# A change to a kernel

A Trainium2 kernel in Tile. Each change is traced through the code before it is run; then its result is given, and at the end why.

## The inputs

From the reference program:

~~~python
kernel_name = 'mk_seq_preln_d2_jaxref_r8_fac3f7'
~~~

The reference program's inputs, by name, type and shape:

~~~text
L0_attn_x: float32 [4, 1024, 128]
L0_attn_wq: float32 [128, 128]
L0_attn_bq: float32 [128]
L0_attn_wk: float32 [128, 128]
L0_attn_bk: float32 [128]
L0_attn_wv: float32 [128, 128]
L0_attn_bv: float32 [128]
L0_attn_wo: float32 [128, 128]
L0_attn_bo: float32 [128]
L0_attn_gamma: float32 [128]
L0_attn_beta: float32 [128]
L0_ffn_w1_w: float32 [512, 128]
L0_ffn_w1_s: float32 [512]
L0_ffn_w2_w: float32 [512, 128]
L0_ffn_w2_s: float32 [512]
L0_ffn_h1_w: float32 [512, 512]
L0_ffn_h1_s: float32 [512]
L0_ffn_h2_w: float32 [512, 512]
L0_ffn_h2_s: float32 [512]
L0_ffn_w3_w: float32 [128, 512]
L0_ffn_w3_s: float32 [128]
L1_attn_Wq: float32 [128, 128]
L1_attn_Wk: float32 [128, 128]
L1_attn_Wv: float32 [128, 128]
L1_attn_Wg: float32 [128, 128]
L1_attn_Wgk1: float32 [128, 16]
L1_attn_Wgk2: float32 [16, 128]
L1_attn_bgk2: float32 [128]
L1_attn_g_norm_w: float32 [16]
L1_attn_Wo: float32 [128, 128]
L1_ffn_W1: float32 [128, 32]
L1_ffn_b1: float32 [32]
L1_ffn_W2: float32 [32, 8]
L1_ffn_b2: float32 [8]
L1_ffn_Wa: float32 [8, 128, 512]
L1_ffn_Wb: float32 [8, 512, 128]
~~~

## The kernel

This version passes the check below.

~~~python
import math
from collections import deque
from contextlib import ExitStack
import concourse.bass as bass
import concourse.tile as tile
from concourse import mybir
from concourse.masks import make_identity
F32 = mybir.dt.float32
F32R = mybir.dt.float32r
I32 = mybir.dt.int32
AF = mybir.ActivationFunctionType
ALU = mybir.AluOpType
AX = mybir.AxisListType
PSUM = bass.MemoryType.PSUM
P = 128
B, S, E = 4, 1024, 128
NT = B * S // P
TPB = S // P
EPS = 1e-5
class Block:
    def __init__(self, ctx: ExitStack, tc: tile.TileContext, ins, out):
        self.tc, self.nc, self.ins, self.out = tc, tc.nc, ins, out
        nc = self.nc
        self.const = ctx.enter_context(tc.tile_pool(name="const", bufs=1))
        self.xs = self.ctile([P, NT, E], "xs")
        self.ident = self.ctile([P, P], "ident")
        make_identity(nc, self.ident)
        self.mhalf = self.ctile([P, 16], "mhalf")
        nc.gpsimd.memset(self.mhalf, -0.5)
    def ctile(self, shape, name, dtype=F32):
        return self.const.tile(shape, dtype, name=name, tag=name)
    def load_x(self, x):
        src = x.rearrange("b s e -> (b s) e").rearrange("(n p) e -> p n e", p=P)
        h = TPB // 2
        for n in range(0, NT, h):
            self.nc.sync.dma_start(self.xs[:, n : n + h, :], src[:, n : n + h, :])
    def row_bcast(self, src, name):
        t = self.ctile([P, src.shape[0]], name)
        self.nc.sync.dma_start(t, src.partition_broadcast(P))
        return t
    def load(self, src, name):
        t = self.ctile(list(src.shape), name)
        self.nc.sync.dma_start(t, src)
        return t
    def load_later_weights(self):
        nc, ins = self.nc, self.ins
        self.ffn0_w, self.ffn0_s = {}, {}
        for name in ("w1", "w2", "h1", "h2", "w3"):
            w = ins[f"L0_ffn_{name}_w"]
            self.ffn0_w[name] = t = self.ctile([P, w.shape[0] // P, w.shape[1]], f"{name}_nat")
            nc.sync.dma_start(t, w.rearrange("(c p) i -> p c i", p=P))
            with nc.allow_non_contiguous_dma(reason="at most 512 words"):
                self.ffn0_s[name] = self.load(
                    ins[f"L0_ffn_{name}_s"].rearrange("(c p) -> p c", p=P), f"{name}_s"
                )
        self.gla_w = {
            name: self.load(ins[f"L1_attn_{name}"], f"g{name}")
            for name in ("Wq", "Wk", "Wv", "Wg", "Wgk1", "Wgk2")
        }
        heads = 8
        wo = ins["L1_attn_Wo"].rearrange("(h j) e -> j h e", h=heads)
        self.gla_w["Wo"] = t = self.ctile([P, E], "gWo")
        for j in range(wo.shape[0]):
            nc.sync.dma_start(t[j * heads : (j + 1) * heads, :], wo[j])
        self.gla_w["bgk2"] = self.load(ins["L1_attn_bgk2"].unsqueeze(1), "gbgk2")
        self.gla_w["g_norm_w"] = self.row_bcast(ins["L1_attn_g_norm_w"], "gg_norm_w")
        self.moe_w = {
            "W1": self.load(ins["L1_ffn_W1"], "mW1"),
            "b1": self.load(ins["L1_ffn_b1"].unsqueeze(1), "mb1"),
            "W2": self.load(ins["L1_ffn_W2"], "mW2"),
            "b2": self.row_bcast(ins["L1_ffn_b2"], "mb2"),
        }
    def norm_stats(self, pool, src, n):
        nc = self.nc
        st = pool.tile([P, n, 6], F32, name="ln_st", tag=f"ln_st{n}")
        mv = pool.tile([P, n, 2], F32, name="ln_mv", tag=f"ln_mv{n}")
        rs = pool.tile([P, n], F32, name="ln_rs", tag=f"ln_rs{n}")
        for i in range(n):
            nc.vector.bn_stats(st[:, i, :], src[:, i, :])
        for i in range(n):
            nc.vector.bn_aggr(mv[:, i, :], st[:, i, :])
        nc.vector.tensor_scalar(rs, mv[:, :, 1], EPS, None, ALU.add)
        nc.gpsimd.tensor_tensor(rs, rs, self.mhalf[:, :n], ALU.pow)
        return mv, rs
    def norm_apply(self, dst, src, mv, rs, i):
        self.nc.vector.tensor_scalar(
            dst, src, mv[:, i, 0:1], rs[:, i : i + 1], ALU.subtract, ALU.mult
        )
    def attention(self):
        tc, nc, ins, xs, ident = self.tc, self.nc, self.ins, self.xs, self.ident
        NC, D, T = 16, 8, 64
        NSET = 2
        NT2 = 4
        KH = 512
        scale = 1.0 / math.sqrt(D)
        with ExitStack() as ctx:
            cp = ctx.enter_context(tc.tile_pool(name="a_const", bufs=1))
            batchp = ctx.enter_context(tc.tile_pool(name="a_batch", bufs=2))
            work = ctx.enter_context(tc.tile_pool(name="a_work", bufs=2))
            expp = ctx.enter_context(tc.tile_pool(name="a_exp", bufs=5))
            ps_big = ctx.enter_context(tc.tile_pool(name="a_psb", bufs=3, space=PSUM))
            ps_acc = ctx.enter_context(tc.tile_pool(name="a_psa", bufs=1, space=PSUM))
            ps_misc = ctx.enter_context(tc.tile_pool(name="a_psm", bufs=1, space=PSUM))
            def ct(shape, name, dtype=F32):
                return cp.tile(shape, dtype, name=name, tag=name)
            wpad = {}
            for key in ("wq", "wk"):
                nat = ct([P, NC, D], f"{key}_nat")
                nc.sync.dma_start(nat, ins[f"L0_attn_{key}"].rearrange("i (c d) -> i c d", d=D))
                wp = ct([P, NC, 4, D], f"{key}_pad")
                nc.vector.tensor_copy(wp, nat.unsqueeze(2).to_broadcast([P, NC, 4, D]))
                wpad[key] = wp.rearrange("p c r d -> p c (r d)")
            b4 = {"wq": ct([P, NC], "bq4"), "wk": ct([P, NC], "bk4")}
            for key, bkey in (("wq", "bq"), ("wk", "bk")):
                src = ins[f"L0_attn_{bkey}"].rearrange("(c d) -> d c", d=D)
                with nc.allow_non_contiguous_dma(reason="128 words"):
                    for j in range(16):
                        nc.scalar.dma_start(b4[key][D * j : D * j + D, :], src)
            take, sign = {}, {}
            for key, m in (("wq", D), ("wk", 2 * D)):
                take[key], sign[key] = ct([P, 1], f"{key}_take"), ct([P, 1], f"{key}_sign")
                nc.vector.tensor_reduce(
                    take[key],
                    ident.rearrange("p (g h m) -> p g h m", h=2, m=m)[:, :, 1, :],
                    AX.XY,
                    ALU.add,
                )
                nc.vector.tensor_scalar(sign[key], take[key], -2.0, 1.0, ALU.mult, ALU.add)
            ones = ct([P, P], "a_ones", F32R)
            nc.vector.tensor_scalar(ones, ident, 0.0, 1.0, ALU.mult, ALU.add)
            wv = ct([P, 8, 2, D], "wv")
            nc.sync.dma_start(
                wv, ins["L0_attn_wv"].rearrange("i (h l d) -> i h l d", l=2, d=D)
            )
            wo = ct([P, E], "wo")
            nc.sync.dma_start(wo, ins["L0_attn_wo"])
            bvb = ct([P, 8, D], "bvb")
            bsrc = ins["L0_attn_bv"].rearrange("(h l d) -> l h d", l=2, d=D)
            for cl in range(2):
                nc.scalar.dma_start(
                    bvb[cl * T : (cl + 1) * T], bsrc[cl].partition_broadcast(T)
                )
            bo_b, gamma_b, beta_b = (
                self.row_bcast(ins[f"L0_attn_{k}"], f"{k}_b") for k in ("bo", "gamma", "beta")
            )
            self.load_later_weights()
            vaug = [ct([P, 8, 8, 32], f"vaug{i}") for i in range(2)]
            mxpad = [ct([P, 4, P], f"mxpad{i}") for i in range(2)]
            for t in vaug:
                nc.gpsimd.memset(t, 1.0)
            for t in mxpad:
                nc.gpsimd.memset(t, 0.0)
            def misc():
                return ps_misc.tile([P, 512], F32, name="misc", tag="misc")
            def prepare(hf):
                bt = {}
                for key in ("q", "k"):
                    bt[key] = batchp.tile([P, NSET, NC, T], F32R, name=f"{key}{hf}", tag=key)
                bt["v"] = vaug[hf % 2]
                bt["xnb"] = batchp.tile([P, NT2, E], F32, name=f"xnb{hf}", tag="xnb")
                xn = batchp.tile([P, NT2, E], F32, name=f"xn{hf}", tag="xn", bufs=1)
                xnT = batchp.tile([P, NT2 * P], F32, name=f"xnT{hf}", tag="xnT", bufs=1)
                x_h = xs[:, hf * NT2 : (hf + 1) * NT2, :]
                got = {}
                def stats():
                    got["ln"] = self.norm_stats(work, x_h, NT2)
                def apply():
                    for n in range(NT2):
                        self.norm_apply(xn[:, n, :], x_h[:, n, :], *got["ln"], n)
                    nc.gpsimd.tensor_tensor(
                        bt["xnb"], xn, bo_b.unsqueeze(1).to_broadcast([P, NT2, E]), ALU.add
                    )
                def turn():
                    ps = misc()
                    for n in range(NT2):
                        nc.tensor.transpose(ps[:, n * P : (n + 1) * P], xn[:, n, :], ident)
                    nc.scalar.copy(xnT, ps)
                def project(key, c0):
                    ps = misc()
                    ps3 = ps.rearrange("p (c n) -> p c n", c=4)
                    xj = xnT.rearrange("p (i j t) -> p j i t", j=4, t=T)
                    for cc in range(4):
                        for j in range(4):
                            nc.tensor.matmul(
                                ps3[32 * j : 32 * j + 32, cc, :],
                                wpad[key][:, c0 + cc, :],
                                xj[:, j],
                                start=True,
                                stop=True,
                            )
                    raw = work.tile([P, 4, NSET, T], F32, name="raw", tag="raw")
                    nc.vector.tensor_tensor(
                        raw,
                        ps3.rearrange("p c (i t) -> p c i t", t=T),
                        b4[key][:, c0 : c0 + 4].unsqueeze(2).unsqueeze(3)
                        .to_broadcast([P, 4, NSET, T]),
                        ALU.add,
                    )
                    hi = work.tile([P, 4, NSET, T], F32R, name="hi", tag="hi")
                    nc.vector.tensor_scalar(hi, raw, sign[key], None, ALU.mult)
                    nc.gpsimd.tensor_scalar(raw, raw, take[key], None, ALU.mult)
                    nc.gpsimd.tensor_tensor(
                        bt[key[1]][:, :, c0 : c0 + 4, :].rearrange("p i c t -> p c i t"),
                        hi.bitcast(F32),
                        raw,
                        ALU.add,
                    )
                def values():
                    ps = misc()
                    ps3 = ps.rearrange("p (g n) -> p g n", g=8)
                    for g in range(8):
                        for cl in range(2):
                            nc.tensor.matmul(
                                ps3[cl * T : (cl + 1) * T, g, :],
                                xnT[:, g * T : (g + 1) * T],
                                wv[:, :, cl, :],
                                start=True,
                                stop=True,
                            )
                    nc.vector.tensor_tensor(
                        bt["v"][:, :, :, 0:D],
                        ps3.rearrange("p g (c d) -> p g c d", d=D),
                        bvb.unsqueeze(1).to_broadcast([P, 8, 8, D]),
                        ALU.add,
                    )
                todo = [(0, stats), (0, apply), (1, turn)]
                for k in ("wq", "wk"):
                    todo += [(1, lambda k=k, c=c: project(k, c)) for c in range(0, NC, 4)]
                todo += [(1, values)]
                return bt, todo
            def maxima(s, bt, i):
                mTs[s] = mT = work.tile([P, NC * T], F32R, name="mT", tag="mT")
                qf = bt["q"][:, i].rearrange("p c t -> p (c t)")
                kf = bt["k"][:, i].rearrange("p c t -> p (c t)")
                nm = work.tile([P, 2, 8, 4], F32, name="nm", tag="nm")
                def step(n, jp):
                    ch, kh = n // 2, n % 2
                    ps = ps_big.tile([P, 2, KH], F32, name="mx", tag="big")
                    for jj in range(2):
                        j = 2 * jp + jj
                        nc.tensor.matmul(
                            ps[:, jj, :],
                            qf[32 * j : 32 * j + 32, ch * P : (ch + 1) * P],
                            kf[32 * j : 32 * j + 32, kh * KH : (kh + 1) * KH],
                            start=True,
                            stop=True,
                        )
                    nc.vector.tensor_reduce(
                        nm[:, kh, ch, 2 * jp : 2 * jp + 2], ps, AX.X, ALU.max, negate=True
                    )
                def place(h):
                    mp = mxpad[h]
                    def turn():
                        ps = misc()
                        for c in range(4):
                            nc.tensor.transpose(ps[:, c * P : (c + 1) * P], mp[:, c, :], ident)
                        nc.scalar.copy(mT[:, h * KH : (h + 1) * KH], ps)
                    sl = slice(4 * h, 4 * h + 4)
                    least = work.tile([P, 4, 4], F32, name="least", tag="least")
                    nc.vector.tensor_tensor(least, nm[:, 0, sl, :], nm[:, 1, sl, :], ALU.min)
                    hi = work.tile([P, 4, 4], F32R, name="mhi", tag="mhi")
                    nc.vector.tensor_copy(hi, least)
                    mp4 = mp.rearrange("p c (j r) -> p c j r", r=32)
                    nc.gpsimd.tensor_copy(mp4[:, :, :, 0], hi.bitcast(F32))
                    nc.gpsimd.tensor_tensor(
                        mp4[:, :, :, 1], least, hi.bitcast(F32), ALU.subtract
                    )
                    after.append((1, turn))
                for n in range(16):
                    for jp in (1, 0):
                        step(n, jp)
                        yield
                    if n % 8 == 7:
                        after.append((0, lambda h=n // 8: place(h)))
            def finish(hf, i, qh, oacc, ctok, xnb):
                got = {}
                def evacuate():
                    got["o"] = work.tile([P, KH], F32, name="o", tag="o", bufs=1)
                    nc.scalar.copy(got["o"], oacc)
                def normalize():
                    ps = misc()
                    for c in range(4):
                        nc.tensor.transpose(
                            ps[:, c * P : (c + 1) * P], got["o"][:, c * P : (c + 1) * P], ident
                        )
                    ps4 = ps.rearrange("p (c j r) -> p c j r", c=4, r=32)
                    rc = work.tile([P, 4, 4], F32, name="rc", tag="rc")
                    nc.vector.reciprocal(rc, ps4[:, :, :, D])
                    cv = ctok.rearrange("p h (q c l d) -> p q l c h d", q=2, l=2, d=D)
                    for cl in range(2):
                        rows = slice(cl * T, (cl + 1) * T)
                        for jl in range(2):
                            nc.vector.tensor_tensor(
                                cv[jl * T : (jl + 1) * T, qh, cl],
                                ps4[rows, :, jl::2, 0:D],
                                rc[rows, :, jl::2].unsqueeze(3).to_broadcast([T, 4, 2, D]),
                                ALU.mult,
                            )
                def project():
                    ps = misc()
                    for h in range(2):
                        nc.tensor.transpose(ps[:, h * P : (h + 1) * P], ctok[:, h, :], ident)
                    ctxT = work.tile([P, 2 * P], F32, name="ctxT", tag="ctxT")
                    nc.scalar.copy(ctxT, ps[:, : 2 * P])
                    got["cT"] = ctxT
                def output():
                    ps = misc()
                    for h in range(2):
                        nc.tensor.matmul(
                            ps[:, h * E : (h + 1) * E],
                            got["cT"][:, h * P : (h + 1) * P],
                            wo,
                            start=True,
                            stop=True,
                        )
                    y = work.tile([P, 2, E], F32, name="y", tag="y")
                    nc.vector.tensor_tensor(
                        y,
                        ps[:, : 2 * E].rearrange("p (h e) -> p h e", h=2),
                        xnb[:, 2 * i : 2 * i + 2, :],
                        ALU.add,
                    )
                    got["y"] = y
                    got["ln"] = self.norm_stats(work, y, 2)
                def residual():
                    y = got["y"]
                    z = work.tile([P, 2, E], F32, name="z", tag="z")
                    for h in range(2):
                        self.norm_apply(z[:, h, :], y[:, h, :], *got["ln"], h)
                    n0 = hf * NT2 + 2 * i
                    xt = xs[:, n0 : n0 + 2, :]
                    def row(t):
                        return t.unsqueeze(1).to_broadcast([P, 2, E])
                    nc.gpsimd.tensor_tensor(z, z, row(gamma_b), ALU.mult)
                    nc.gpsimd.tensor_tensor(z, z, row(beta_b), ALU.add)
                    nc.gpsimd.tensor_tensor(xt, xt, z, ALU.add)
                evacuate()
                after.append((1, normalize))
                if qh:
                    after.extend([(1, project), (1, output), (0, residual)])
            def weighted(pend):
                for j in range(4):
                    nc.tensor.matmul(
                        pend["oacc"][32 * j : 32 * j + 32, :],
                        pend["v"][:, j, pend["ch"], :],
                        pend["p"][j // 2][:, j % 2, :],
                        start=pend["ch"] == 0,
                        stop=pend["ch"] == 7,
                    )
                if pend["ch"] == 7:
                    pend["finish"]()
            n_half = NT // NT2
            sets = [(hf, i) for hf in range(n_half) for i in range(NSET)]
            after = deque()
            ahead = deque()
            mTs = {}
            halves = {}
            LEAD = 10
            def all_maxima():
                for s, (hf, i) in enumerate(sets):
                    while i == 0 and ahead:
                        ahead.popleft()[1]()
                    yield from maxima(s, halves[hf], i)
            halves[0], todo = prepare(0)
            for _, f in todo:
                f()
            follow = all_maxima()
            manual = tc.manual_schedule(engines={mybir.EngineType.PE})
            manual.__enter__()
            for _ in range(LEAD):
                for jp in range(2):
                    next(follow)
                while after:
                    after.popleft()[1]()
            def others():
                for queue in (after, ahead):
                    if queue:
                        banks, f = queue.popleft()
                        f()
                        if banks:
                            return
            pend = None
            for s, (hf, i) in enumerate(sets):
                cur = halves[hf]
                if i == 0 and hf + 1 < n_half:
                    halves[hf + 1], todo = prepare(hf + 1)
                    ahead.extend(todo)
                qf = cur["q"][:, i].rearrange("p c t -> p (c t)")
                kf = cur["k"][:, i].rearrange("p c t -> p (c t)")
                ctok = work.tile([P, 2, E], F32, name="ctok", tag="ctok")
                for qh in range(2):
                    oacc = ps_acc.tile([P, KH], F32, name="oacc", tag="oacc")
                    for ch in range(8):
                        mT = mTs[s]
                        pt = []
                        for jp in range(2):
                            ps = ps_big.tile([P, 2, KH], F32, name="sc", tag="big")
                            for jj in range(2):
                                rows = slice(32 * (2 * jp + jj), 32 * (2 * jp + jj) + 32)
                                nc.tensor.matmul(
                                    ps[:, jj, :],
                                    kf[rows, ch * P : (ch + 1) * P],
                                    qf[rows, qh * KH : (qh + 1) * KH],
                                    start=True,
                                    stop=False,
                                )
                            for jj in range(2):
                                rows = slice(32 * (2 * jp + jj), 32 * (2 * jp + jj) + 32)
                                nc.tensor.matmul(
                                    ps[:, jj, :],
                                    ones[rows, :],
                                    mT[rows, qh * KH : (qh + 1) * KH],
                                    start=False,
                                    stop=True,
                                )
                            pr = expp.tile([P, 2, KH], F32, name="pr", tag="pr")
                            nc.scalar.activation(pr, ps, AF.Exp, scale=scale)
                            pt.append(pr)
                            next(follow, None)
                            if jp:
                                if pend:
                                    weighted(pend)
                            else:
                                others()
                        pend = dict(
                            oacc=oacc, v=cur["v"][:, 4 * i : 4 * i + 4], ch=ch, p=pt,
                            finish=(lambda a=(hf, i, qh, oacc, ctok, cur["xnb"]): finish(*a))
                            if ch == 7 else None,
                        )
            manual.__exit__(None, None, None)
            weighted(pend)
            while after:
                after.popleft()[1]()
    def turned_norm(self, pool, ps_pool, src, tag, n, keep=None):
        nc = self.nc
        mv, rs = self.norm_stats(pool, src, n)
        xn = keep
        if xn is None:
            xn = pool.tile([P, n, E], F32, name=f"{tag}n", tag=f"{tag}n")
        out = pool.tile([P, n * P], F32, name=f"{tag}T", tag=f"{tag}T")
        for h in range(0, n, 4):
            ps = ps_pool.tile([P, 512], F32, name=f"{tag}ps", tag="turn")
            for k in range(4):
                self.norm_apply(xn[:, h + k, :], src[:, h + k, :], mv, rs, h + k)
                nc.tensor.transpose(ps[:, k * P : (k + 1) * P], xn[:, h + k, :], self.ident)
            nc.vector.tensor_copy(out[:, h * P : (h + 4) * P], ps)
        return out
    def ffn0(self):
        tc, nc, xs, ident = self.tc, self.nc, self.xs, self.ident
        FC, TB = 4, 512
        w_nat = self.ffn0_w
        with ExitStack() as ctx:
            cp = ctx.enter_context(tc.tile_pool(name="f_const", bufs=1))
            work = ctx.enter_context(tc.tile_pool(name="f_work", bufs=2))
            ps_t = ctx.enter_context(tc.tile_pool(name="f_pst", bufs=2, space=PSUM))
            ps_m = ctx.enter_context(tc.tile_pool(name="f_psm", bufs=6, space=PSUM))
            wT = {}
            for name in ("w1", "w2", "h1", "h2", "w3"):
                nat = w_nat[name]
                oc_n, ic_n = nat.shape[1], nat.shape[2] // P
                t = cp.tile([P, ic_n, oc_n * P], F32, name=f"{name}T", tag=f"{name}T")
                for ic in range(ic_n):
                    ps = ps_t.tile([P, 512], F32, name="wps", tag="turn")
                    for oc in range(oc_n):
                        nc.tensor.transpose(
                            ps[:, oc * P : (oc + 1) * P], nat[:, oc, ic * P : (ic + 1) * P], ident
                        )
                    nc.any.tensor_copy(t[:, ic, :], ps[:, : oc_n * P])
                wT[name] = t
            sc = self.ffn0_s
            def linear(name, src, oc):
                ps = ps_m.tile([P, TB], F32, name="mm", tag="mm")
                n = wT[name].shape[1]
                for ic in range(n):
                    nc.tensor.matmul(
                        ps,
                        wT[name][:, ic, oc * P : (oc + 1) * P],
                        src[:, ic, :],
                        start=ic == 0,
                        stop=ic == n - 1,
                    )
                return ps
            def col(name, oc):
                return sc[name][:, oc : oc + 1]
            n_blocks = B * S // TB
            turned = self.turned_norm(work, ps_t, xs[:, 0:4, :], "f", 4)
            for blk in range(n_blocks):
                xT = turned.unsqueeze(1)
                h = work.tile([P, FC, TB], F32, name="h", tag="h")
                for oc in range(FC):
                    gate = linear("w1", xT, oc)
                    val = linear("w2", xT, oc)
                    sg = work.tile([P, TB], F32, name="sg", tag="sg")
                    nc.scalar.activation(sg, gate, AF.Silu, scale=col("w1", oc))
                    nc.vector.scalar_tensor_tensor(
                        h[:, oc, :], val, col("w2", oc), sg, ALU.mult, ALU.mult
                    )
                if blk + 1 < n_blocks:
                    n1 = 4 * (blk + 1)
                    turned = self.turned_norm(work, ps_t, xs[:, n1 : n1 + 4, :], "f", 4)
                for name in ("h1", "h2"):
                    g = work.tile([P, FC, TB], F32, name=f"g_{name}", tag=f"g_{name}")
                    for oc in range(FC):
                        ps = linear(name, h, oc)
                        nc.scalar.activation(g[:, oc, :], ps, AF.Gelu, scale=col(name, oc))
                    h = g
                ps = linear("w3", h, 0)
                yT = work.tile([P, TB], F32, name="yT", tag="yT")
                nc.vector.tensor_scalar(yT, ps, col("w3", 0), None, ALU.mult)
                self.add_turned(ps_t, yT, 4 * blk)
    def add_turned(self, ps_pool, yT, n0):
        nc = self.nc
        ps = ps_pool.tile([P, 512], F32, name="yps", tag="turn")
        for k in range(4):
            nc.tensor.transpose(ps[:, k * P : (k + 1) * P], yT[:, k * P : (k + 1) * P], self.ident)
        xt = self.xs[:, n0 : n0 + 4, :]
        nc.vector.tensor_tensor(xt, ps.rearrange("p (k e) -> p k e", k=4), xt, ALU.add)
    def gla(self):
        tc, nc, xs, ident = self.tc, self.nc, self.xs, self.ident
        H, HK, HV, GLR, HB = 8, 16, 16, 16, 512
        NH = S // HB
        with ExitStack() as ctx:
            cp = ctx.enter_context(tc.tile_pool(name="g_const", bufs=1))
            batchp = ctx.enter_context(tc.tile_pool(name="g_batch", bufs=2))
            work = ctx.enter_context(tc.tile_pool(name="g_work", bufs=2))
            ps_t = ctx.enter_context(tc.tile_pool(name="g_pst", bufs=2, space=PSUM))
            ps_v = ctx.enter_context(tc.tile_pool(name="g_psv", bufs=4, space=PSUM))
            ps_o = ctx.enter_context(tc.tile_pool(name="g_pso", bufs=1, space=PSUM))
            def ct(shape, name):
                return cp.tile(shape, F32, name=name, tag=name)
            nat = self.gla_w
            wgk1, wgk2, wo = nat["Wgk1"], nat["Wgk2"], nat["Wo"]
            bgk, gn_row = nat["bgk2"], nat["g_norm_w"]
            eps = ct([P, 1], "geps")
            nc.vector.memset(eps, EPS)
            wg = ct([P, HV, H], "gWg_p")
            nc.vector.tensor_copy(wg, nat["Wg"].rearrange("i (h j) -> i j h", h=H))
            wv_rep = ct([P, HV, H, HK], "gWv_rep")
            nc.vector.tensor_copy(
                wv_rep,
                nat["Wv"].rearrange("i (h j) -> i j h", h=H).unsqueeze(3)
                .to_broadcast([P, HV, H, HK]),
            )
            sel = ct([P, 4, 4, H], "gsel")
            nc.vector.memset(sel, 0.0)
            for a in range(4):
                nc.vector.tensor_reduce(
                    sel[:, a, a, :], ident.rearrange("p (h k) -> p h k", k=HK), AX.X, ALU.add
                )
            hmask = ct([P, H], "ghmask")
            nc.vector.tensor_reduce(
                hmask, ident.rearrange("p (j h) -> p h j", h=H), AX.X, ALU.add
            )
            mean = ct([P, HV, H], "gmean")
            nc.vector.tensor_scalar(
                mean, hmask.unsqueeze(1).to_broadcast([P, HV, H]), 1.0 / HV, None, ALU.mult
            )
            jm = ct([P, HV], "gjm")
            nc.vector.tensor_reduce(jm, ident.rearrange("p (j h) -> p j h", h=H), AX.X, ALU.add)
            nc.vector.tensor_tensor(jm, jm, gn_row, ALU.mult)
            gn = ct([P, 1], "ggn")
            nc.vector.tensor_reduce(gn, jm, AX.X, ALU.add)
            def bank(name):
                return ps_t.tile([P, HB], F32, name=name, tag="turn")
            def prepare(b):
                n0 = b * TPB
                xT = self.turned_norm(batchp, ps_t, xs[:, n0 : n0 + TPB, :], "g", TPB)
                qT = batchp.tile([P, S], F32, name="qT", tag="qT")
                kT = batchp.tile([P, S], F32, name="kT", tag="kT")
                dec = batchp.tile([P, S], F32, name="dec", tag="dec")
                low = work.tile([P, S], F32, name="low", tag="low", bufs=1)
                nc.scalar.preload_act_table_set("natural_log_exp_and_others")
                for hb in range(NH):
                    cols = slice(hb * HB, (hb + 1) * HB)
                    ps = bank("qps")
                    nc.tensor.matmul(ps, nat["Wq"], xT[:, cols], start=True, stop=True)
                    nc.scalar.mul(qT[:, cols], ps, HK ** -0.5)
                    ps = bank("kps")
                    nc.tensor.matmul(ps, nat["Wk"], xT[:, cols], start=True, stop=True)
                    nc.scalar.copy(kT[:, cols], ps)
                    ps = bank("lps")
                    nc.tensor.matmul(ps[:GLR], wgk1, xT[:, cols], start=True, stop=True)
                    lr = work.tile([GLR, HB], F32, name="lr", tag="lr")
                    nc.vector.tensor_copy(lr, ps[:GLR])
                    ps = bank("zps")
                    nc.tensor.matmul(ps, wgk2, lr, start=True, stop=True)
                    nc.vector.tensor_scalar(low[:, cols], ps, bgk, 0.0, ALU.add, ALU.min)
                    nc.scalar.activation(dec[:, cols], ps, AF.Abs, bias=bgk)
                nc.scalar.activation(dec, dec, AF.Exp, scale=-1.0)
                nc.scalar.activation(dec, dec, AF.Ln, bias=1.0)
                nc.gpsimd.tensor_tensor(low, low, dec, ALU.subtract)
                nc.scalar.activation(dec, low, AF.Exp, scale=1.0 / 16.0)
                return xT, qT, kT, dec
            cur = prepare(0)
            for b in range(B):
                xT, qT, kT, dec = cur
                acc = [ps_o.tile([P, HB], F32, name=f"acc{hb}", tag=f"acc{hb}") for hb in range(NH)]
                def gather(a, qhs):
                    for hb in range(NH):
                        for jq in range(4):
                            nc.tensor.matmul(
                                acc[hb][32 * jq : 32 * jq + 32, :],
                                sel[:, a].rearrange("p a h -> p (a h)"),
                                qhs[jq][:, hb * HB : (hb + 1) * HB],
                                start=a == 0,
                                stop=a == 3,
                            )
                pend = None
                for a in range(4):
                    qhs = []
                    for jq in range(4):
                        j = 4 * jq + a
                        kv = work.tile([P, S], F32, name="kv", tag="kv")
                        for hb in range(NH):
                            cols = slice(hb * HB, (hb + 1) * HB)
                            vr = ps_v.tile([P, HB], F32, name="vr", tag="vr")
                            nc.tensor.matmul(
                                vr,
                                wv_rep[:, j].rearrange("p h k -> p (h k)"),
                                xT[:, cols],
                                start=True,
                                stop=True,
                            )
                            nc.vector.tensor_tensor(kv[:, cols], vr, kT[:, cols], ALU.mult)
                        hs = work.tile([P, S], F32, name="hs", tag="hs")
                        nc.vector.tensor_tensor_scan(hs, dec, kv, 0.0, ALU.mult, ALU.add)
                        qh = work.tile([P, S], F32, name="qh", tag="qh", bufs=8)
                        nc.gpsimd.tensor_tensor(qh, hs, qT, ALU.mult)
                        qhs.append(qh)
                    if pend:
                        gather(*pend)
                    pend = (a, qhs)
                if b + 1 < B:
                    cur = prepare(b + 1)
                gather(*pend)
                gated = work.tile([P, S], F32, name="gated", tag="gated")
                rms = work.tile([P, S], F32, name="rms", tag="rms", bufs=1)
                for hb in range(NH):
                    cols = slice(hb * HB, (hb + 1) * HB)
                    nc.scalar.activation(rms[:, cols], acc[hb], AF.Square)
                    ps = bank("ms")
                    nc.tensor.matmul(
                        ps, mean.rearrange("p j h -> p (j h)"), rms[:, cols], start=True, stop=True
                    )
                    nc.scalar.activation(rms[:, cols], ps, AF.Ln, bias=eps)
                nc.scalar.activation(rms, rms, AF.Exp, scale=-0.5)
                for hb in range(NH):
                    cols = slice(hb * HB, (hb + 1) * HB)
                    nc.vector.scalar_tensor_tensor(
                        gated[:, cols], acc[hb], gn, rms[:, cols], ALU.mult, ALU.mult
                    )
                    ps = bank("gps")
                    nc.tensor.matmul(
                        ps, wg.rearrange("p j h -> p (j h)"), xT[:, cols], start=True, stop=True
                    )
                    sg = work.tile([P, HB], F32, name="sg", tag="sg")
                    nc.scalar.activation(sg, ps, AF.Silu)
                    nc.gpsimd.tensor_tensor(gated[:, cols], gated[:, cols], sg, ALU.mult)
                    ps = bank("ops")
                    for k in range(4):
                        lo = hb * HB + k * P
                        nc.tensor.matmul(
                            ps[:, k * E : (k + 1) * E],
                            gated[:, lo : lo + P],
                            wo,
                            start=True,
                            stop=True,
                        )
                    n0 = b * TPB + 4 * hb
                    xt = xs[:, n0 : n0 + 4, :]
                    nc.vector.tensor_tensor(xt, ps.rearrange("p (k e) -> p k e", k=4), xt, ALU.add)
    def moe(self):
        tc, nc, ins, xs = self.tc, self.nc, self.ins, self.xs
        Z, K, RH, FF, FC, TB = 8, 3, 32, 512, 4, 512
        with ExitStack() as ctx:
            cp = ctx.enter_context(tc.tile_pool(name="m_const", bufs=1))
            batchp = ctx.enter_context(tc.tile_pool(name="m_batch", bufs=2))
            work = ctx.enter_context(tc.tile_pool(name="m_work", bufs=2))
            ps_t = ctx.enter_context(tc.tile_pool(name="m_pst", bufs=2, space=PSUM))
            ps_h = ctx.enter_context(tc.tile_pool(name="m_psh", bufs=4, space=PSUM))
            ps_z = ctx.enter_context(tc.tile_pool(name="m_psz", bufs=2, space=PSUM))
            def ct(shape, name, dtype=F32):
                return cp.tile(shape, dtype, name=name, tag=name)
            w1, b1, w2, b2 = (self.moe_w[k] for k in ("W1", "b1", "W2", "b2"))
            before = ct([P, Z, Z], "mbefore")
            nc.vector.memset(before, 0.0)
            zone = ct([P, Z], "mzone")
            rank_no = ct([P, K, Z], "mrank_no")
            for e in range(Z):
                if e:
                    nc.vector.memset(before[:, e, :e], 1.0)
                nc.vector.memset(zone[:, e : e + 1], float(e * P))
            for k in range(K):
                nc.vector.memset(rank_no[:, k, :], float(k))
            row_i = ct([P, 1], "mrow_i", I32)
            nc.gpsimd.iota(row_i, [[0, 1]], base=0, channel_multiplier=1)
            row_f = ct([P, 1], "mrow_f")
            nc.vector.tensor_copy(row_f, row_i)
            wa_rows = ins["L1_ffn_Wa"].rearrange("e d f -> (e d) f")
            wb_rows = ins["L1_ffn_Wb"].rearrange("e (p c) d -> (e p) (c d)", c=FC)
            def route(b, xT):
                pooled = work.tile([P, 1], F32, name="pooled", tag="pooled")
                nc.vector.tensor_reduce(pooled, xT, AX.X, ALU.add)
                ps = ps_t.tile([P, 512], F32, name="r1", tag="turn")
                nc.tensor.matmul(ps[:RH, 0:1], w1, pooled, start=True, stop=True)
                hid = work.tile([RH, 1], F32, name="hid", tag="hid")
                nc.scalar.activation(hid, ps[:RH, 0:1], AF.Tanh, bias=b1, scale=1.0 / S)
                hid_all = work.tile([RH, P], F32, name="hid_all", tag="hid_all")
                nc.vector.tensor_copy(hid_all, hid.to_broadcast([RH, P]))
                ps = ps_t.tile([P, 512], F32, name="r2", tag="turn")
                nc.tensor.matmul(ps[:, :Z], hid_all, w2, start=True, stop=True)
                lg = work.tile([P, Z], F32, name="lg", tag="lg")
                nc.vector.tensor_tensor(lg, ps[:, :Z], b2, ALU.add)
                nmax = work.tile([P, 1], F32, name="nmax", tag="nmax")
                nc.vector.tensor_reduce(nmax, lg, AX.X, ALU.max, negate=True)
                pr = work.tile([P, Z], F32, name="pr", tag="pr")
                nc.scalar.activation(pr, lg, AF.Exp, bias=nmax)
                tot = work.tile([P, 1], F32, name="tot", tag="tot")
                nc.vector.tensor_reduce(tot, pr, AX.X, ALU.add)
                nc.vector.reciprocal(tot, tot)
                nc.vector.tensor_scalar(pr, pr, tot, None, ALU.mult)
                other = pr.unsqueeze(1).to_broadcast([P, Z, Z])
                own = pr.unsqueeze(2).to_broadcast([P, Z, Z])
                gt = work.tile([P, Z, Z], F32, name="gt", tag="gt")
                eq = work.tile([P, Z, Z], F32, name="eq", tag="eq")
                nc.vector.tensor_tensor(gt, other, own, ALU.is_gt)
                nc.vector.tensor_tensor(eq, other, own, ALU.is_equal)
                nc.vector.tensor_tensor(eq, eq, before, ALU.mult)
                nc.vector.tensor_tensor(gt, gt, eq, ALU.add)
                rank = work.tile([P, Z], F32, name="rank", tag="rank")
                nc.vector.tensor_reduce(rank, gt, AX.X, ALU.add)
                hot = work.tile([P, K, Z], F32, name="hot", tag="hot")
                nc.vector.tensor_tensor(
                    hot, rank.unsqueeze(1).to_broadcast([P, K, Z]), rank_no, ALU.is_equal
                )
                pick = work.tile([P, K, Z], F32, name="pick", tag="pick")
                nc.vector.tensor_tensor(
                    pick, hot, pr.unsqueeze(1).to_broadcast([P, K, Z]), ALU.mult
                )
                wt = work.tile([P, K], F32, name="wt", tag="wt")
                nc.vector.tensor_reduce(wt, pick, AX.X, ALU.add)
                nc.vector.tensor_reduce(tot, wt, AX.X, ALU.add)
                nc.vector.reciprocal(tot, tot)
                nc.vector.tensor_scalar(wt, wt, tot, None, ALU.mult)
                nc.vector.tensor_tensor(
                    hot, hot, zone.unsqueeze(1).to_broadcast([P, K, Z]), ALU.mult
                )
                at = work.tile([P, K], F32, name="at", tag="at")
                nc.vector.tensor_reduce(at, hot, AX.X, ALU.add)
                nc.vector.tensor_scalar(at, at, row_f, None, ALU.add)
                at_i = work.tile([P, K], I32, name="at_i", tag="at_i")
                nc.vector.tensor_copy(at_i, at)
                zones = []
                for k in range(K):
                    wa = batchp.tile([P, FF], F32, name=f"wa{k}", tag=f"wa{k}")
                    wb = batchp.tile([P, FC * E], F32, name=f"wb{k}", tag=f"wb{k}")
                    for t, src in ((wa, wa_rows), (wb, wb_rows)):
                        nc.gpsimd.indirect_dma_start(
                            out=t,
                            out_offset=None,
                            in_=src,
                            in_offset=bass.IndirectOffsetOnAxis(ap=at_i[:, k : k + 1], axis=0),
                        )
                    nc.vector.tensor_scalar(wb, wb, wt[:, k : k + 1], None, ALU.mult)
                    zones.append((wa.rearrange("d (p c) -> d c p", c=FC), wb))
                return zones
            def prepare(b):
                x_b = xs[:, b * TPB : (b + 1) * TPB, :]
                xn = batchp.tile([P, TPB, E], F32, name="xn", tag="xn")
                xT = self.turned_norm(batchp, ps_t, x_b, "m", TPB, keep=xn)
                zones = route(b, xT)
                nc.gpsimd.tensor_tensor(x_b, x_b, xn, ALU.add)
                return xT, zones
            dst = self.out.rearrange("b s e -> (b s) e").rearrange("(n p) e -> p n e", p=P)
            cur = prepare(0)
            for b in range(B):
                xT, zones = cur
                for hb in range(S // TB):
                    zT = ps_z.tile([P, TB], F32, name="zT", tag="zT")
                    steps = [(k, fc) for k in range(K) for fc in range(FC)]
                    pend = []
                    def down():
                        n, g = pend.pop(0)
                        k, fc = steps[n]
                        nc.tensor.matmul(
                            zT,
                            zones[k][1][:, fc * E : (fc + 1) * E],
                            g,
                            start=n == 0,
                            stop=n == len(steps) - 1,
                        )
                    for n, (k, fc) in enumerate(steps):
                        ps = ps_h.tile([P, TB], F32, name="up", tag="up")
                        nc.tensor.matmul(
                            ps,
                            zones[k][0][:, fc, :],
                            xT[:, hb * TB : (hb + 1) * TB],
                            start=True,
                            stop=True,
                        )
                        g = work.tile([P, TB], F32, name="g", tag="g", bufs=4)
                        nc.scalar.activation(g, ps, AF.Gelu_apprx_tanh)
                        pend.append((n, g))
                        if len(pend) > 2:
                            down()
                    if hb == 0 and b + 1 < B:
                        cur = prepare(b + 1)
                    while pend:
                        down()
                    zS = work.tile([P, TB], F32, name="zS", tag="zS")
                    nc.vector.tensor_copy(zS, zT)
                    n0 = b * TPB + 4 * hb
                    self.add_turned(ps_t, zS, n0)
                    nc.sync.dma_start(dst[:, n0 : n0 + 4, :], xs[:, n0 : n0 + 4, :])
def tile_block(tc, ins, out):
    with ExitStack() as ctx:
        k = Block(ctx, tc, ins, out)
        k.load_x(ins["L0_attn_x"])
        k.attention()
        k.ffn0()
        k.gla()
        k.moe()
_INS = [
    "L0_attn_x", "L0_attn_wq", "L0_attn_bq", "L0_attn_wk", "L0_attn_bk", "L0_attn_wv",
    "L0_attn_bv", "L0_attn_wo", "L0_attn_bo", "L0_attn_gamma", "L0_attn_beta",
    "L0_ffn_w1_w", "L0_ffn_w1_s", "L0_ffn_w2_w", "L0_ffn_w2_s", "L0_ffn_h1_w", "L0_ffn_h1_s",
    "L0_ffn_h2_w", "L0_ffn_h2_s", "L0_ffn_w3_w", "L0_ffn_w3_s",
    "L1_attn_Wq", "L1_attn_Wk", "L1_attn_Wv", "L1_attn_Wg", "L1_attn_Wgk1", "L1_attn_Wgk2",
    "L1_attn_bgk2", "L1_attn_g_norm_w", "L1_attn_Wo",
    "L1_ffn_W1", "L1_ffn_b1", "L1_ffn_W2", "L1_ffn_b2", "L1_ffn_Wa", "L1_ffn_Wb",
]
def kernel(**inputs):
    import numpy as np
    import concourse.bacc as bacc
    from concourse.bass_utils import run_bass_kernel_spmd
    nc = bacc.Bacc("TRN2", target_bir_lowering=False, num_devices=1)
    arrays, args = {}, {}
    for name in _INS:
        a = np.ascontiguousarray(inputs[name])
        arrays[f"in_{name}"] = a
        args[name] = nc.dram_tensor(
            f"in_{name}", a.shape, mybir.dt.from_np(a.dtype), kind="ExternalInput"
        ).ap()
    out = nc.dram_tensor("out_0", (B, S, E), F32, kind="ExternalOutput").ap()
    with tile.TileContext(nc) as tc:
        tile_block(tc, args, out)
    r = run_bass_kernel_spmd(nc, [arrays], core_ids=[0])
    return r.results[0]["out_0"]
~~~

## The check

Each version is built for the chip and then run in the instruction-level simulator with its race detector on. The run must end, and the outputs must be finite and agree with the reference within bounds. A version can fail by a data race, a semaphore race, a deadlock, NaN or inf, wrong values, a read of memory that it has not written, or a refusal by the build. The simulator fills memory that was never written with NaN and refuses most reads of bytes that still belong to an earlier tile. Tile gives a tile its slot at its first write; tiles of one tag take their slots in the order in which the code first writes them, while other ready work may be reordered; a deadlock over slots is found when the kernel is built.

## Change 1, to the kernel above

~~~diff
--- before.py
+++ after.py
@@ -269,9 +269,9 @@
                 for n in range(16):
                     for jp in (1, 0):
                         step(n, jp)
+                        if n % 8 == 7 and jp == 0:
+                            after.append((0, lambda h=n // 8: place(h)))
                         yield
-                    if n % 8 == 7:
-                        after.append((0, lambda h=n // 8: place(h)))
             def finish(hf, i, qh, oacc, ctok, xnb):
                 got = {}
                 def evacuate():
@@ -394,6 +394,8 @@
                         mT = mTs[s]
                         pt = []
                         for jp in range(2):
+                            if jp and pend:
+                                weighted(pend)
                             ps = ps_big.tile([P, 2, KH], F32, name="sc", tag="big")
                             for jj in range(2):
                                 rows = slice(32 * (2 * jp + jj), 32 * (2 * jp + jj) + 32)
@@ -416,12 +418,9 @@
                             pr = expp.tile([P, 2, KH], F32, name="pr", tag="pr")
                             nc.scalar.activation(pr, ps, AF.Exp, scale=scale)
                             pt.append(pr)
+                            if not jp:
+                                others()
                             next(follow, None)
-                            if jp:
-                                if pend:
-                                    weighted(pend)
-                            else:
-                                others()
                         pend = dict(
                             oacc=oacc, v=cur["v"][:, 4 * i : 4 * i + 4], ch=ch, p=pt,
                             finish=(lambda a=(hf, i, qh, oacc, ctok, cur["xnb"]): finish(*a))
~~~

### Trace

1. The hunks, in order.
   - Hunk 1, `maxima`: `after.append((0, lambda h=n // 8: place(h)))` moves ahead of the `yield` of step (n, jp=0). It touches `nm`, `mxpad[h]`, `mT` and the deque `after`.
   - Hunk 2: `weighted(pend)` moves ahead of the jp=1 score tile. It touches `oacc`, tag `pr` and the scalar copy in `evacuate`.
   - Hunk 3: at jp=0 `others()` now comes before `next(follow, None)`. It touches tag `misc`, the deques, and tag `big`.

2. Does `place` read `nm` too early? `step(7, 0)` is called before the append, and `(1, 0)` makes jp=0 the last. For h=0, `sl` is ch 0..3, written by n=0..7 for both `kh`. For h=1 it is n=8..15. Every element has its reduce earlier in code. `h` is bound by default, so a later n does not change it.

3. Lead-in, LEAD=10, two `next` each. The append falls in call 16, trip 8, and `while after` drains `place(0)` and its `turn` there. The `mT` half for qh=0 is written before the main loop. Calls 17..20 do n=8 and 9.

4. Is the qh=1 half of `mT` written before its first score? Set 0 has 12 steps left, and the twelfth main-loop `next` is ch=5, jp=1. Its append is now made there. At ch=6, jp=0 `others()` pops `place(1)`, which appends `turn`; at ch=7, jp=0 `turn` runs. The scores of qh=1, ch=0 follow. Had the append stayed after the yield, the reversed order would have missed one trip; hunk 1 supplies it exactly.

5. The half for the next set: n=7 of set s+1 is main-loop call 12+16=28, which is qh=1, ch=5, jp=1. `place(0)` runs at ch=6 and `turn` at ch=7, ahead of the next set's ch=0. Could finish work block it? `weighted` of the previous set's last chunk runs at ch=0, jp=1 and queues four items. They pop at ch=1, 2, 3 and 4, so the queue is empty at ch=5. In qh=1 only `normalize` is queued, popped at ch=1. Last set: its twelfth call appends `place(1)`; the thirteenth finds the generator ended and returns None.

6. Does the lookahead supply change? Twelve `ahead` items. Set 0 pops them at qh=0 ch=0..6 (seven) and qh=1 ch=0, 2, 3, 4, 5 (five). In set 2 ten pop, and set 3 takes the last two at ch=0 and ch=4. Maxima of the next half begins at call 13, ch=6, after that.

7. Slot order for `xnb`, two slots: the third tile's first write is `apply` of half 2, at set 2 ch=4. `output` of set 1 reads the first tile at ch=3, so the release precedes it. Slots of `vaug`: the last `weighted` on half 0 is at set 2, ch=0, jp=1, and `values` comes in set 3.

8. Tag `pr`, five slots: at the moved `weighted`, two previous tiles and one current are live; the second current one comes afterwards. Peak is three, smaller than before.

9. `oacc`, one slot: the new tile's first write is `weighted` at ch=1, jp=1. The old tile's ch=7 matmuls and `nc.scalar.copy(got["o"], oacc)` are issued at ch=0, jp=1. No tile waits on a later reader. Tag `o`, one slot, is read by `normalize` at ch=1, before the next evacuation eight chunks on.

10. Tag `big`, three slots: the order stays sc, mx, sc, mx. Each tile's reader is issued directly after its matmuls, so none needs later PE work. `misc`, one slot: every function that takes it also issues its reader before returning, `values` and `normalize` included. `nm`, two slots: `place(1)` of set s now reads before set s+1's first reduce, which relaxes the order.

11. Could PE in manual order form a cycle? `weighted` waits on exps of the prior chunk, already issued. The evacuation on ScalarE waits for matmuls placed before the jp=1 scores. All waits point backward in code.

12. PSUM accumulation: the Trainium skill's PSUM page says `first_mm` clears only the bank × quadrants written. `weighted` writes the `oacc` bank, with each j in its own quadrant, while the scores write `big` banks. The moved group stands before the score group opens, and neither touches the other's bits. Banks total 6+1+1=8, unchanged. All operands keep their engines and shapes.

13. Weighing: no fault found. The riskiest access is the score read of `mT[rows, qh * KH : (qh + 1) * KH]` at ch=0. It is closed by the append before `yield` at call 12 or 28, leaving two `others()` trips for place and turn. The forecast is a pass.

Verdict before the run: it passes the check (chance of passing: 95 in 100).

### Result

The version passed the check. It also gave the right result on a Trainium2 chip.

## Why change 1 passed

A near version read memory that it had not written, or went out of bounds:

~~~text
RuntimeError: Attempt to read data for sbuf tensor mT_462 (id: 77) accessed memory that's uninitialized
~~~

From that version to this one:

~~~diff
--- before.py
+++ after.py
@@ -270,7 +270,7 @@
                     for jp in (1, 0):
                         step(n, jp)
+                        if n % 8 == 7 and jp == 0:
+                            after.append((0, lambda h=n // 8: place(h)))
                         yield
-                    if n % 8 == 7:
-                        after.append((0, lambda h=n // 8: place(h)))
             def finish(hf, i, qh, oacc, ctok, xnb):
                 got = {}
~~~

The easiest place to break is the score matmul's read of `mT[rows, qh * KH : (qh + 1) * KH]` at ch=0. For set 0 with qh=1, the lead-in spent 20 steps, so `step(15, 0)` is the twelfth main-loop `next`, at ch=5, jp=1. With the append before `yield`, `place(1)` is queued there. `others()` runs it at ch=6 and its `turn`, which writes the second half of `mT`, at ch=7. The next chunk's scores read it.

In the near version the generator stops at `yield` first. It appends only when resumed by the thirteenth `next`, at ch=6, jp=0, and there `others()` has already run. `place(1)` then runs at ch=7 and `turn` at ch=0 of qh=1, after the jp=0 scores were written. That gives the message's uninitialized read of `mT_462`; likely this set 0 read, since the message names only the tensor.

The starting kernel kept the late append safe because `next(follow, None)` stood before `others()`, so the append at ch=6 was served in that same trip.

The deciding rule comes from the code: both queued items need an `others()` trip before ch=0, and a read must follow its write in the order written. The message confirms it. That the chip also gives the right result is reported for this version; the near version on the chip is not run.

The trace in hindsight. The forecast was right. Step 4 decided it: call 12 at ch=5, place at ch=6, turn at ch=7, and it foresaw that an append left after the yield "would have missed one trip", which the near version's run bears out. Step 5 recounts correctly: call 28 is qh=1, ch=5, jp=1, with the older finish items gone by ch=4. The lookahead count of seven plus five, then ten plus two, also recounts. The pass closes the doubts about slots of `oacc`, `xnb` and `pr` and about a cycle in the manual PE order, as far as the build and the simulator show. No step rested on left-out lines.

To carry over. When a call that serves a work queue is moved ahead of the generator step that fills it, count the trips from append to the first read of the result, noting that code after a `yield` runs only at the next resume.
